# Expert phase of the sync engine: block loads issued further ahead, block stores delayed by the pipeline lag

A Trainium2 kernel in raw Bass, reviewed for correctness before it was run.

## The reference

~~~python
import numpy as np
import jax
import jax.numpy as jnp
def _softmax(x, axis=-1):
    return jax.nn.softmax(x, axis=axis)
def _gelu(x):
    return jax.nn.gelu(x, approximate=True)
def _silu(x):
    return jax.nn.silu(x)
def _sigmoid(x):
    return jax.nn.sigmoid(x)
def _layernorm(x, axis=-1, eps=1e-05):
    m = jnp.mean(x, axis=axis, keepdims=True)
    v = jnp.var(x, axis=axis, keepdims=True)
    return (x - m) / jnp.sqrt(v + eps)
def _scatter_add(tgt, idx, src, axis=0):
    return tgt.at[idx].add(src)
def _segment_sum(src, seg, n):
    return jax.ops.segment_sum(src, seg, n)
kernel_name = 'mk_macaron_d1_jaxref_r8_60652c'
def setup_inputs(seed: int=0):
    np.random.seed(seed)
    _w = jnp.asarray
    def _L0_attn_setup():
        import jax, jax.numpy as jnp
        import numpy as np
        B, S, D = (4, 256, 128)
        key = jax.random.key(seed)
        k1, k2, k3, k4 = jax.random.split(key, 4)
        x = jax.random.normal(k1, (B, S, D), dtype=jnp.float32)
        Qw = jax.random.normal(k2, (D, D), dtype=jnp.float32) / 40
        Kw = jax.random.normal(k3, (D, D), dtype=jnp.float32) / 40
        Vw = jax.random.normal(k4, (D, D), dtype=jnp.float32) / 40
        return {'x': x, 'Qw': Qw, 'Kw': Kw, 'Vw': Vw}
    _L0_attn_in = _L0_attn_setup()
    def _L0_ffn_setup():
        import jax, jax.numpy as jnp
        import numpy as np
        B, S, D, H, E = (2, 256, 128, 512, 8)
        key = jax.random.key(seed)
        k0, k1, k2, k3 = jax.random.split(key, 4)
        x = jax.random.normal(k0, (B, S, D), dtype=jnp.float32)
        router_w = jax.random.normal(k1, (E, D), dtype=jnp.float32) * 0.02
        w1 = jax.random.normal(k2, (E, D, H), dtype=jnp.float32) * 0.02
        w2 = jax.random.normal(k3, (E, H, D), dtype=jnp.float32) * 0.02
        return {'x': x, 'router_w': router_w, 'w1': w1, 'w2': w2}
    _L0_ffn_in = _L0_ffn_setup()
    _d = {'L0_attn_x': _L0_attn_in['x'], 'L0_attn_Qw': _L0_attn_in['Qw'], 'L0_attn_Kw': _L0_attn_in['Kw'], 'L0_attn_Vw': _L0_attn_in['Vw'], 'L0_ffn_router_w': _L0_ffn_in['router_w'], 'L0_ffn_w1': _L0_ffn_in['w1'], 'L0_ffn_w2': _L0_ffn_in['w2']}
    _x0 = _d['L0_attn_x']
    _d['L0_attn_x'] = jax.random.normal(jax.random.fold_in(jax.random.key(seed), 1), (4, 512, 128), dtype=_x0.dtype)
    del _x0
    return _d
def reference(L0_attn_x, L0_attn_Qw, L0_attn_Kw, L0_attn_Vw, L0_ffn_router_w, L0_ffn_w1, L0_ffn_w2):
    def _L0_attn_ref(x, Qw, Kw, Vw):
        import jax, jax.numpy as jnp
        import numpy as np
        B, S, D = (4, 256, 128)
        Q = x @ Qw
        K = x @ Kw
        V = x @ Vw
        d = x.shape[-1]
        S_len = x.shape[-2]
        mask = jnp.where(jnp.tril(jnp.ones((S_len, S_len), dtype=x.dtype)) == 0, -jnp.inf, 0.0).astype(x.dtype)
        scores = jnp.einsum('bqd,bkd->bqk', Q, K) / jnp.sqrt(jnp.asarray(d, x.dtype))
        scores = scores + mask
        attn = jax.nn.softmax(scores, axis=-1)
        return jnp.einsum('bqk,bkd->bqd', attn, V)
    def _L0_ffn_ref(x, router_w, w1, w2):
        import jax, jax.numpy as jnp
        import numpy as np
        B, S, D, H, E = (2, 256, 128, 512, 8)
        b, s, d = x.shape
        e = router_w.shape[0]
        xf = x.reshape(-1, d)
        probs = jax.nn.softmax(xf @ router_w.T, axis=-1)
        topv, topi = jax.lax.top_k(probs, 2)
        topv = topv / (topv.sum(axis=-1, keepdims=True) + 1e-09)
        cw = (jax.nn.one_hot(topi, e, dtype=xf.dtype) * topv[..., None]).sum(axis=1)
        h = jax.nn.gelu(jnp.einsum('td,edh->teh', xf, w1), approximate=False)
        y = jnp.einsum('teh,ehd->ted', h, w2)
        out = jnp.einsum('te,ted->td', cw, y)
        return out.reshape(b, s, d)
    x = L0_attn_x
    x = x + 0.5 * _L0_ffn_ref(_layernorm(x, axis=-1), L0_ffn_router_w, L0_ffn_w1, L0_ffn_w2)
    x = x + _L0_attn_ref(_layernorm(x, axis=-1), L0_attn_Qw, L0_attn_Kw, L0_attn_Vw)
    x = x + 0.5 * _L0_ffn_ref(_layernorm(x, axis=-1), L0_ffn_router_w, L0_ffn_w1, L0_ffn_w2)
    return x
_drawn_inputs = setup_inputs
def setup_inputs(seed=0):
    import zlib
    import numpy as np
    out = dict(_drawn_inputs(seed))
    spreads = {}
    factors = {'L0_attn_Qw': 8.0, 'L0_attn_Kw': 8.0}
    for name, (base, spread) in spreads.items():
        noise = np.random.default_rng([zlib.crc32(name.encode()), seed]).standard_normal(out[name].shape)
        drawn = base * np.exp(spread * noise) if base else spread * noise
        out[name] = jnp.asarray(drawn.astype(out[name].dtype))
    for name, factor in factors.items():
        out[name] = (out[name] * factor).astype(out[name].dtype)
    return out
~~~

## The kernel before

This version passed the check below.

~~~python
from contextlib import ExitStack
import concourse.bass as bass
from concourse import mybir
F32 = mybir.dt.float32
F32R = mybir.dt.float32r
BF16 = mybir.dt.bfloat16
I32 = mybir.dt.int32
ALU = mybir.AluOpType
ACT = mybir.ActivationFunctionType
AX = mybir.AxisListType.X
P = 128
D = 128
H = 512
E = 8
TOP = 2
BATCH, SEQ = 4, 512
TILES = BATCH * SEQ // P
GROUPS = 2
GT = TILES // GROUPS
HALF = GT // 2
HC = H // P
MAX_BLOCKS = (GT * P * TOP + (P - 1) * E) // P
LAG = 3
UNROLL = 4
LOOPS = (MAX_BLOCKS - LAG) // UNROLL
assert LOOPS * UNROLL + LAG == MAX_BLOCKS
LN_EPS = 1e-5
TOPK_EPS = 1e-9
SCORE_SCALE = float(D) ** -0.5
MASKED = -3.0e38
RSQRT_MAGIC = float(0x5F3759DF)
NEWTON_STEPS = 3
def macaron(nc, x, q_w, k_w, v_w, router_w, w1, w2, out):
    with ExitStack() as ctx:
        def sb(name, shape, dt=F32):
            return ctx.enter_context(nc.sbuf_tensor(name, shape, dt))
        def sem(name):
            return ctx.enter_context(nc.semaphore(name))
        slots_in = [nc.dram_tensor(f"slots_in{g}", (MAX_BLOCKS * P, D), F32).ap() for g in range(GROUPS)]
        slots_out = [nc.dram_tensor(f"slots_out{g}", (MAX_BLOCKS * P, D), F32).ap() for g in range(GROUPS)]
        w1_raw, w2_raw = sb("w1_raw", [P, E, H]), sb("w2_raw", [P, E, HC, D])
        w1_hi, w1_lo = sb("w1_hi", [P, E * H], F32R), sb("w1_lo", [P, E * H], F32R)
        w2_hi, w2_lo = sb("w2_hi", [P, E * H], F32R), sb("w2_lo", [P, E * H], F32R)
        qw, kw, vw = sb("qw", [P, D]), sb("kw", [P, D]), sb("vw", [P, D])
        router_rows, router_T = sb("router_rows", [E, D]), sb("router_T", [P, E])
        ident, ident16 = sb("ident", [P, P]), sb("ident16", [P, P], BF16)
        before16 = sb("before16", [P, P], BF16)
        ones16 = sb("ones16", [P, P], BF16)
        causal16 = sb("causal16", [P, P], BF16)
        rev_e = sb("rev_e", [P, E])
        block_floor = sb("block_floor", [P, E, GT])
        block_no = sb("block_no", [1, MAX_BLOCKS, E - 1])
        zeros = sb("zeros", [P, MAX_BLOCKS * D])
        xs = sb("xs", [P, TILES, D])
        xn = [sb(f"xn{g}", [P, GT, D]) for g in range(GROUPS)]
        stats, moments = sb("stats", [P, GT, 6]), sb("moments", [P, GT, 2])
        var_eps, rstd, newton = sb("var_eps", [P, GT]), sb("rstd", [P, GT]), sb("newton", [P, GT])
        half_bits = sb("half_bits", [P, GT], I32)
        nT = sb("nT", [P, 2, HALF * P])
        logit, shifted, expd = sb("logit", [P, GT, E]), sb("shifted", [P, GT, E]), sb("expd", [P, GT, E])
        key, logit2, work = sb("key", [P, GT, E]), sb("logit2", [P, GT, E]), sb("work", [P, GT, E])
        pick1, pick2 = sb("pick1", [P, GT, E]), sb("pick2", [P, GT, E])
        picked16 = sb("picked16", [P, GT, E], BF16)
        top, best = sb("top", [P, GT]), sb("best", [P, GT])
        prob1, prob2, den = sb("prob1", [P, GT]), sb("prob2", [P, GT]), sb("den", [P, GT])
        gate = [sb(f"gate{g}", [P, TOP, GT]) for g in range(GROUPS)]
        over = sb("over", [P, E, GT])
        n_blocks, last_block, first_block = sb("n_blocks", [P, E]), sb("last_block", [P, E]), sb("first_block", [P, E])
        slot = sb("slot", [P, GT, E])
        slot_f = sb("slot_f", [P, TOP, GT])
        slot_of = [sb(f"slot_of{g}", [P, TOP, GT], I32) for g in range(GROUPS)]
        past = sb("past", [1, MAX_BLOCKS, E - 1])
        expert_f = sb("expert_f", [1, MAX_BLOCKS])
        expert_at = [sb(f"expert_at{g}", [1, MAX_BLOCKS], I32) for g in range(GROUPS)]
        xb = [sb(f"xb{k}", [P, D]) for k in range(UNROLL)]
        xT_hi = [sb(f"xT_hi{k}", [P, P], F32R) for k in range(2)]
        xT_lo = [sb(f"xT_lo{k}", [P, P], F32R) for k in range(2)]
        act = [sb(f"act{k}", [P, H]) for k in range(2)]
        aT_hi = [sb(f"aT_hi{k}", [P, H], F32R) for k in range(2)]
        aT_lo = [sb(f"aT_lo{k}", [P, H], F32R) for k in range(2)]
        yb = [sb(f"yb{k}", [P, D]) for k in range(UNROLL)]
        y_rows = [sb(f"y_rows{g}", [P, GT, TOP, D]) for g in range(GROUPS)]
        QT, KT, V = sb("QT", [P, SEQ]), sb("KT", [P, SEQ]), sb("V", [P, HALF, D])
        probs = [sb(f"probs{k}", [P, SEQ]) for k in range(2)]
        probs_T = sb("probs_T", [P, SEQ])
        neg_max, exp_bias = sb("neg_max", [P, TILES]), sb("exp_bias", [P, TILES])
        row_sum, row_inv = sb("row_sum", [P, TILES]), sb("row_inv", [P, TILES])
        bank = [ctx.enter_context(nc.psum_tensor(f"bank{k}", [P, 512], F32)) for k in range(8)]
        xT_ps, h_ps, aT_ps, y_ps = bank[0:2], bank[2:4], bank[4:6], bank[6:8]
        nT_ps = bank[0:2]
        logit_ps, rank_ps, count_ps, router_ps = bank[2], bank[3], bank[4], bank[5]
        q_ps, k_ps, v_ps, s_ps, pT_ps, o_ps = bank[2], bank[3], bank[4], bank[5:7], bank[7], bank[0:2]
        x_in = [sem(f"x_in{g}") for g in range(GROUPS)]
        router_in, attn_w_in, w1_in, w2_in = sem("router_in"), sem("attn_w_in"), sem("w1_in"), sem("w2_in")
        consts, zeros_set, slots_zeroed = sem("consts"), sem("zeros_set"), sem("slots_zeroed")
        router_T_ps, router_T_sb = sem("router_T_ps"), sem("router_T_sb")
        w_hi_done, w_lo_done = sem("w_hi_done"), sem("w_lo_done")
        dve_step = sem("dve_step")
        normed, nT_written, nT_copied, nT_used = sem("normed"), sem("nT_written"), sem("nT_copied"), sem("nT_used")
        shifted_ready, expd_ready = sem("shifted_ready"), sem("expd_ready")
        picked_ready, ranked, routed = sem("picked_ready"), sem("ranked"), sem("routed")
        scattered = [sem(f"scattered{g}") for g in range(GROUPS)]
        gathered = [[sem(f"gathered{g}_{t}") for t in range(GT)] for g in range(GROUPS)]
        x_loaded = [sem(f"x_loaded{k}") for k in range(UNROLL)]
        y_stored = [sem(f"y_stored{k}") for k in range(UNROLL)]
        xT_ready, xhi_ready, xlo_ready = sem("xT_ready"), sem("xhi_ready"), sem("xlo_ready")
        h_ready, act_ready, aT_ready = sem("h_ready"), sem("act_ready"), sem("aT_ready")
        ahi_ready, alo_ready, y_ready, y_copied = sem("ahi_ready"), sem("alo_ready"), sem("y_ready"), sem("y_copied")
        q_written, k_written = sem("q_written"), sem("k_written")
        q_copied, k_copied, v_copied = sem("q_copied"), sem("k_copied"), sem("v_copied")
        scored, bias_ready, exped = sem("scored"), sem("bias_ready"), sem("exped")
        pT_written, pT_copied, o_written, attended = sem("pT_written"), sem("pT_copied"), sem("o_written"), sem("attended")
        combined, out_stored = sem("combined"), sem("out_stored")
        block = ctx.enter_context(nc.Block())
        NORM_OF_ROUTE = [0, 1, 3, 5]
        NORM_OF_ATTEND = [2, 4]
        def group_tiles(g):
            return range(g * GT, (g + 1) * GT)
        def nth(c, i):
            return c + UNROLL * i
        def uses(c, i):
            return c // UNROLL + 1 + i
        def run_steps(eng, p, step):
            base = p * MAX_BLOCKS
            for s in range(LAG):
                step([L for L in range(LAG + 1) if s - L >= 0], base + s, s, 0)
            with eng.Fori(0, LOOPS) as i:
                for j in range(UNROLL):
                    step(list(range(LAG + 1)), base + LAG + j, LAG + j, i)
            for s in range(MAX_BLOCKS, MAX_BLOCKS + LAG):
                step([L for L in range(LAG + 1) if s - L < MAX_BLOCKS], base + s, s, 0)
        @block.sync
        def _(sp):
            x_tiles = x.rearrange("b (t p) d -> p (b t) d", p=P)
            for g in range(GROUPS):
                for h in range(2):
                    t0 = g * GT + h * HALF
                    sp.dma_start(xs[:, t0:t0 + HALF, :], x_tiles[:, t0:t0 + HALF, :]).then_inc(x_in[g], 16)
                if g == 0:
                    sp.dma_start(router_rows[:], router_w).then_inc(router_in, 16)
            for e in range(0, E, 2):
                sp.dma_start(w1_raw[:, e:e + 2, :], w1[e:e + 2].rearrange("e d h -> d e h")).then_inc(w1_in, 16)
            for e in range(0, E, 2):
                sp.dma_start(w2_raw[:, e:e + 2], w2[e:e + 2].rearrange("e (c p) d -> p e c d", p=P)).then_inc(w2_in, 16)
            for dst, src in ((qw, q_w), (kw, k_w), (vw, v_w)):
                sp.dma_start(dst[:], src).then_inc(attn_w_in, 16)
            def load(g, b, c, i):
                k = c % UNROLL
                if c >= UNROLL:
                    sp.wait_ge(xT_ready, nth(c, i) - UNROLL + 1)
                sp.dma_start(xb[k][:], slots_in[g][bass.ds(b * P, P), :]).then_inc(x_loaded[k], 16)
            def store(g, b, c, i):
                k = c % UNROLL
                sp.wait_ge(y_copied, nth(c, i) + 1)
                sp.dma_start(slots_out[g][bass.ds(b * P, P), :], yb[k][:]).then_inc(y_stored[k], 16)
            def expert_phase(p):
                g = p % GROUPS
                base = p * MAX_BLOCKS
                sp.wait_ge(scattered[g], 16 * TOP * GT * (p // GROUPS + 1))
                for b in range(UNROLL):
                    load(g, b, base + b, 0)
                with sp.Fori(0, LOOPS - 1) as i:
                    for j in range(UNROLL):
                        store(g, j + UNROLL * i, base + j, i)
                        load(g, j + UNROLL * (i + 1), base + j + UNROLL, i)
                for b in range(UNROLL * (LOOPS - 1), MAX_BLOCKS):
                    store(g, b, base + b, 0)
                    if b + UNROLL < MAX_BLOCKS:
                        load(g, b + UNROLL, base + b + UNROLL, 0)
            for p in range(2 * GROUPS):
                expert_phase(p)
            o_tiles = out.rearrange("b (t p) d -> p (b t) d", p=P)
            for g in range(GROUPS):
                for h in range(2):
                    t0 = g * GT + h * HALF
                    sp.wait_ge(combined, (GROUPS + g) * GT + (h + 1) * HALF)
                    sp.dma_start(o_tiles[:, t0:t0 + HALF, :], xs[:, t0:t0 + HALF, :]).then_inc(out_stored, 16)
            sp.wait_ge(out_stored, 16 * 2 * GROUPS)
        @block.gpsimd
        def _(pool):
            pool.memset(zeros[:], 0.0).then_inc(zeros_set, 1)
            pool.memset(ident[:], 0.0).then_inc(consts, 1)
            pool.memset(ident16[:], 0.0).then_inc(consts, 1)
            pool.memset(before16[:], 1.0).then_inc(consts, 1)
            pool.memset(ones16[:], 1.0).then_inc(consts, 1)
            pool.memset(causal16[:], 0.0).then_inc(consts, 1)
            pool.wait_ge(consts, 5)
            for m in (ident, ident16):
                pool.affine_select(out=m[:], in_=m[:], compare_op=ALU.not_equal, fill=1.0, base=0,
                                   pattern=[[-1, P]], channel_multiplier=1).then_inc(consts, 1)
            pool.affine_select(out=before16[:], in_=before16[:], compare_op=ALU.is_gt, fill=0.0, base=0,
                               pattern=[[1, P]], channel_multiplier=-1).then_inc(consts, 1)
            pool.affine_select(out=causal16[:], in_=causal16[:], compare_op=ALU.is_ge, fill=MASKED, base=0,
                               pattern=[[-1, P]], channel_multiplier=1).then_inc(consts, 1)
            pool.iota(rev_e[:], [[-1, E]], base=E, channel_multiplier=0,
                      allow_small_or_imprecise_dtypes=True).then_inc(consts, 1)
            pool.iota(block_floor[:], [[0, E], [P, GT]], base=0, channel_multiplier=0,
                      allow_small_or_imprecise_dtypes=True).then_inc(consts, 1)
            pool.iota(block_no[:], [[1, MAX_BLOCKS], [0, E - 1]], base=0, channel_multiplier=0,
                      allow_small_or_imprecise_dtypes=True).then_inc(consts, 1)
            pool.wait_ge(zeros_set, 1)
            for g in range(GROUPS):
                pool.dma_start(slots_in[g].rearrange("(p n) d -> p (n d)", p=P), zeros[:]).then_inc(slots_zeroed, 16)
            pool.wait_ge(slots_zeroed, 16 * GROUPS)
            def scatter(r):
                g = r % GROUPS
                pool.wait_ge(routed, r + 1)
                for t in range(GT):
                    for k in range(TOP):
                        pool.indirect_dma_start(
                            slots_in[g], bass.IndirectOffsetOnAxis(ap=slot_of[g][:, k, t:t + 1], axis=0),
                            xn[g][:, t, :], None).then_inc(scattered[g], 16)
            def gather(p):
                g = p % GROUPS
                for k in range(UNROLL):
                    done = len([G for G in range((p + 1) * MAX_BLOCKS) if G % UNROLL == k])
                    pool.wait_ge(y_stored[k], 16 * done)
                for t in range(GT):
                    for k in range(TOP):
                        pool.indirect_dma_start(
                            y_rows[g][:, t, k, :], None, slots_out[g],
                            bass.IndirectOffsetOnAxis(ap=slot_of[g][:, k, t:t + 1], axis=0)
                        ).then_inc(gathered[g][t], 16)
            scatter(0)
            scatter(1)
            gather(0)
            gather(1)
            scatter(2)
            scatter(3)
            gather(2)
            gather(3)
        @block.scalar
        def _(sc):
            def copy_nT(n, h):
                idx = 2 * n + h
                sc.wait_ge(nT_written, idx + 1)
                if idx >= 2:
                    sc.wait_ge(nT_used, idx - 1)
                nc.scalar.copy(nT[:, h, :], nT_ps[h][:]).then_inc(nT_copied, 1)
            def route(r):
                for h in range(2):
                    copy_nT(NORM_OF_ROUTE[r], h)
                sc.wait_ge(shifted_ready, r + 1)
                nc.scalar.activation(expd[:], shifted[:], ACT.Exp).then_inc(expd_ready, 1)
            def split_weights():
                for src, dst, arrived in ((w1_raw[:].rearrange("p e h -> p (e h)"), w1_hi, w1_in),
                                          (w2_raw[:].rearrange("p e c d -> p (e c d)"), w2_hi, w2_in)):
                    sc.wait_ge(arrived, 16 * E // 2)
                    for q in range(4):
                        part = slice(q * E * H // 4, (q + 1) * E * H // 4)
                        nc.scalar.copy(dst[:, part], src[:, part]).then_inc(w_hi_done, 1)
            def expert_step(stages, c, b, i):
                if 1 in stages:
                    G, k = nth(c - 1, i), (c - 1) % 2
                    sc.wait_ge(h_ready, G + 1)
                    if c - 1 >= 2:
                        sc.wait_ge(aT_ready, G - 1)
                    nc.scalar.activation(act[k][:], h_ps[k][:], ACT.Gelu).then_inc(act_ready, 1)
                if 2 in stages:
                    G, k = nth(c - 2, i), (c - 2) % 2
                    sc.wait_ge(aT_ready, G + 1)
                    if c - 2 >= 2:
                        sc.wait_ge(y_ready, G - 1)
                    nc.scalar.copy(aT_hi[k][:], aT_ps[k][:]).then_inc(ahi_ready, 1)
            def attend(a):
                for h in range(2):
                    copy_nT(NORM_OF_ATTEND[a], h)
                for h in range(2):
                    B = 2 * a + h
                    sc.wait_ge(q_written, B + 1)
                    if B:
                        sc.wait_ge(scored, HALF * B)
                    nc.scalar.copy(QT[:], q_ps[:]).then_inc(q_copied, 1)
                    sc.wait_ge(nT_used, 2 * NORM_OF_ATTEND[a] + h + 1)
                    if B:
                        sc.wait_ge(o_written, HALF * B)
                    nc.scalar.copy(V[:].rearrange("p t d -> p (t d)"), v_ps[:]).then_inc(v_copied, 1)
                    def soften(i):
                        Q, w = HALF * B + i, (i + 1) * P
                        sc.wait_ge(bias_ready, Q + 1)
                        if Q >= 2:
                            sc.wait_ge(pT_written, Q - 1)
                        nc.scalar.activation(probs[Q % 2][:, 0:w], s_ps[Q % 2][:, 0:w], ACT.Exp,
                                             bias=exp_bias[:, Q:Q + 1], scale=SCORE_SCALE,
                                             accum_out=row_sum[:, Q:Q + 1]).then_inc(exped, 1)
                    def copy_pT(i):
                        Q, w = HALF * B + i, (i + 1) * P
                        sc.wait_ge(pT_written, Q + 1)
                        if Q:
                            sc.wait_ge(o_written, Q)
                        nc.scalar.copy(probs_T[:, 0:w], pT_ps[:, 0:w]).then_inc(pT_copied, 1)
                    soften(0)
                    for i in range(HALF):
                        if i + 1 < HALF:
                            soften(i + 1)
                        copy_pT(i)
            sc.wait_ge(router_T_ps, 1)
            nc.scalar.copy(router_T[:], router_ps[:, 0:E]).then_inc(router_T_sb, 1)
            route(0)
            route(1)
            split_weights()
            run_steps(sc, 0, expert_step)
            run_steps(sc, 1, expert_step)
            attend(0)
            route(2)
            attend(1)
            route(3)
            run_steps(sc, 2, expert_step)
            run_steps(sc, 3, expert_step)
        @block.vector
        def _(dve):
            v = nc.vector
            steps = [0]
            def then(ins):
                ins.then_inc(dve_step, 1)
                steps[0] += 1
                dve.wait_ge(dve_step, steps[0])
                return ins
            def normalise(n, g):
                t0 = g * GT
                for t in range(GT):
                    last = v.bn_stats(stats[:, t, :], xs[:, t0 + t, :])
                then(last)
                for t in range(GT):
                    last = v.bn_aggr(moments[:, t, :], stats[:, t, :])
                then(last)
                then(v.tensor_scalar(var_eps[:], moments[:, :, 1], LN_EPS, None, ALU.add))
                then(v.tensor_scalar(half_bits[:], var_eps[:].bitcast(I32), 1, None, ALU.logical_shift_right))
                then(v.tensor_scalar(rstd[:].bitcast(I32), half_bits[:], -1.0, RSQRT_MAGIC, ALU.mult, ALU.add))
                for _ in range(NEWTON_STEPS):
                    then(v.tensor_tensor(newton[:], rstd[:], rstd[:], ALU.mult))
                    then(v.scalar_tensor_tensor(newton[:], newton[:], -0.5, var_eps[:], ALU.mult, ALU.mult))
                    then(v.scalar_tensor_tensor(rstd[:], newton[:], 1.5, rstd[:], ALU.add, ALU.mult))
                for t in range(GT):
                    v.tensor_scalar(xn[g][:, t, :], xs[:, t0 + t, :], moments[:, t, 0:1], rstd[:, t:t + 1],
                                    ALU.subtract, ALU.mult).then_inc(normed, 1)
            def per_tile(a):
                return a[:].unsqueeze(2).to_broadcast([P, GT, E])
            def pick(scores, chosen):
                then(v.tensor_reduce(top[:], scores[:], AX, ALU.max))
                then(v.tensor_tensor(key[:], scores[:], per_tile(top), ALU.is_equal))
                then(v.tensor_tensor(key[:], key[:], rev_e[:].unsqueeze(1).to_broadcast([P, GT, E]), ALU.mult))
                then(v.tensor_reduce(best[:], key[:], AX, ALU.max))
                then(v.tensor_tensor(chosen[:], key[:], per_tile(best), ALU.is_equal))
            def route(r):
                g, n = r % GROUPS, NORM_OF_ROUTE[r]
                normalise(n, g)
                dve.wait_ge(nT_used, 2 * n + 2)
                then(v.tensor_copy(logit[:], logit_ps[:, 0:GT * E].rearrange("p (t e) -> p t e", e=E)))
                then(v.tensor_reduce(top[:], logit[:], AX, ALU.max))
                v.tensor_tensor(shifted[:], logit[:], per_tile(top), ALU.subtract).then_inc(shifted_ready, 1)
                dve.wait_ge(shifted_ready, r + 1)
                pick(logit, pick1)
                then(v.scalar_tensor_tensor(logit2[:], pick1[:], MASKED, logit[:], ALU.mult, ALU.add))
                pick(logit2, pick2)
                v.tensor_tensor(picked16[:], pick1[:], pick2[:], ALU.add).then_inc(picked_ready, 1)
                dve.wait_ge(expd_ready, r + 1)
                then(v.tensor_reduce(den[:], expd[:], AX, ALU.add))
                then(v.reciprocal(prob1[:], den[:]))
                then(v.tensor_tensor(work[:], expd[:], pick2[:], ALU.mult))
                then(v.tensor_reduce(prob2[:], work[:], AX, ALU.add))
                then(v.tensor_tensor(prob2[:], prob2[:], prob1[:], ALU.mult))
                then(v.scalar_tensor_tensor(den[:], prob1[:], TOPK_EPS, prob2[:], ALU.add, ALU.add))
                then(v.reciprocal(den[:], den[:]))
                then(v.scalar_tensor_tensor(gate[g][:, 0, :], prob1[:], 0.5, den[:], ALU.mult, ALU.mult))
                then(v.scalar_tensor_tensor(gate[g][:, 1, :], prob2[:], 0.5, den[:], ALU.mult, ALU.mult))
                dve.wait_ge(ranked, r + 1)
                then(v.tensor_tensor(over[:], count_ps[:, 0:E].unsqueeze(2).to_broadcast([P, E, GT]),
                                     block_floor[:], ALU.is_gt))
                then(v.tensor_reduce(n_blocks[:], over[:], AX, ALU.add))
                then(v.tensor_tensor_scan(last_block[:], n_blocks[:], n_blocks[:], 0.0, ALU.add, ALU.bypass))
                then(v.tensor_tensor(first_block[:], last_block[:], n_blocks[:], ALU.subtract))
                then(v.scalar_tensor_tensor(
                    slot[:], first_block[:].unsqueeze(1).to_broadcast([P, GT, E]), float(P),
                    rank_ps[:, 0:GT * E].rearrange("p (t e) -> p t e", e=E), ALU.mult, ALU.add))
                for k, chosen in enumerate((pick1, pick2)):
                    then(v.tensor_tensor(work[:], slot[:], chosen[:], ALU.mult))
                    then(v.tensor_reduce(slot_f[:, k, :], work[:], AX, ALU.add))
                then(v.tensor_copy(slot_of[g][:], slot_f[:]))
                then(v.tensor_tensor(past[:], block_no[:],
                                     last_block[0:1, 0:E - 1].unsqueeze(1).to_broadcast([1, MAX_BLOCKS, E - 1]),
                                     ALU.is_ge))
                then(v.tensor_reduce(expert_f[:], past[:], AX, ALU.add))
                v.tensor_scalar(expert_at[g][:], expert_f[:], float(H), None, ALU.mult).then_inc(routed, 1)
            def split_weights():
                part_no = 0
                for src, hi, lo in ((w1_raw[:].rearrange("p e h -> p (e h)"), w1_hi, w1_lo),
                                    (w2_raw[:].rearrange("p e c d -> p (e c d)"), w2_hi, w2_lo)):
                    for q in range(4):
                        part = slice(q * E * H // 4, (q + 1) * E * H // 4)
                        part_no += 1
                        dve.wait_ge(w_hi_done, part_no)
                        v.tensor_tensor(lo[:, part], src[:, part], hi[:, part].bitcast(F32),
                                        ALU.subtract).then_inc(w_lo_done, 1)
            def expert_step(stages, c, b, i):
                if 0 in stages:
                    G, k = nth(c, i), c % 2
                    dve.wait_ge(xT_ready, G + 1)
                    if c >= 2:
                        dve.wait_ge(h_ready, G - 1)
                    v.tensor_copy(xT_hi[k][:], xT_ps[k][:, 0:P]).then_inc(xhi_ready, 1)
                    dve.wait_ge(xhi_ready, G + 1)
                    v.tensor_tensor(xT_lo[k][:], xT_ps[k][:, 0:P], xT_hi[k][:].bitcast(F32),
                                    ALU.subtract).then_inc(xlo_ready, 1)
                if 2 in stages:
                    G, k = nth(c - 2, i), (c - 2) % 2
                    dve.wait_ge(ahi_ready, G + 1)
                    if c - 2 >= 2:
                        dve.wait_ge(y_ready, G - 1)
                    v.tensor_tensor(aT_lo[k][:], aT_ps[k][:], aT_hi[k][:].bitcast(F32),
                                    ALU.subtract).then_inc(alo_ready, 1)
                if 3 in stages:
                    c3 = c - 3
                    G, k = nth(c3, i), c3 % UNROLL
                    dve.wait_ge(y_ready, G + 1)
                    if c3 >= UNROLL:
                        dve.wait_ge(y_stored[k], 16 * (uses(c3, i) - 1))
                    v.tensor_copy(yb[k][:], y_ps[c3 % 2][:, 0:D]).then_inc(y_copied, 1)
            def combine(p):
                g = p % GROUPS
                for t in range(GT):
                    tile = xs[:, g * GT + t, :]
                    dve.wait_ge(gathered[g][t], 16 * TOP * (p // GROUPS + 1))
                    then(v.scalar_tensor_tensor(tile, y_rows[g][:, t, 0, :], gate[g][:, 0, t:t + 1], tile,
                                                ALU.mult, ALU.add))
                    v.scalar_tensor_tensor(tile, y_rows[g][:, t, 1, :], gate[g][:, 1, t:t + 1], tile,
                                           ALU.mult, ALU.add).then_inc(combined, 1)
                dve.wait_ge(combined, (p + 1) * GT)
            def attend(a):
                normalise(NORM_OF_ATTEND[a], a)
                for h in range(2):
                    B = 2 * a + h
                    dve.wait_ge(k_written, B + 1)
                    if B:
                        dve.wait_ge(scored, HALF * B)
                    v.tensor_copy(KT[:], k_ps[:]).then_inc(k_copied, 1)
                    def maxima(i):
                        Q, w = HALF * B + i, (i + 1) * P
                        dve.wait_ge(scored, Q + 1)
                        then(v.reduce_max(neg_max[:, Q:Q + 1], s_ps[Q % 2][:, 0:w], AX, negate=True))
                        v.tensor_scalar(exp_bias[:, Q:Q + 1], neg_max[:, Q:Q + 1], SCORE_SCALE, None,
                                        ALU.mult).then_inc(bias_ready, 1)
                    def finish(i):
                        Q = HALF * B + i
                        dve.wait_ge(exped, Q + 1)
                        then(v.reciprocal(row_inv[:, Q:Q + 1], row_sum[:, Q:Q + 1]))
                        dve.wait_ge(o_written, Q + 1)
                        v.scalar_tensor_tensor(xs[:, Q, :], o_ps[Q % 2][:, 0:D], row_inv[:, Q:Q + 1],
                                               xs[:, Q, :], ALU.mult, ALU.add).then_inc(attended, 1)
                    maxima(0)
                    for i in range(HALF):
                        if i + 1 < HALF:
                            maxima(i + 1)
                        finish(i)
                dve.wait_ge(attended, GT * (a + 1))
            dve.wait_ge(consts, 12)
            dve.wait_ge(x_in[0], 32)
            route(0)
            dve.wait_ge(x_in[1], 32)
            route(1)
            split_weights()
            run_steps(dve, 0, expert_step)
            run_steps(dve, 1, expert_step)
            dve.wait_ge(scattered[0], 16 * TOP * GT)
            combine(0)
            attend(0)
            route(2)
            dve.wait_ge(scattered[1], 16 * TOP * GT)
            combine(1)
            attend(1)
            route(3)
            run_steps(dve, 2, expert_step)
            run_steps(dve, 3, expert_step)
            combine(2)
            combine(3)
        @block.tensor
        def _(pe):
            def transpose_normed(n, g):
                for h in range(2):
                    idx = 2 * n + h
                    if idx >= 2:
                        pe.wait_ge(nT_copied, idx - 1)
                    for t in range(HALF):
                        pe.wait_ge(normed, n * GT + h * HALF + t + 1)
                        mm = nc.tensor.transpose(nT_ps[h][:, t * P:(t + 1) * P], xn[g][:, h * HALF + t, :], ident[:])
                    mm.then_inc(nT_written, 1)
            def route(r):
                g, n = r % GROUPS, NORM_OF_ROUTE[r]
                transpose_normed(n, g)
                if r:
                    pe.wait_ge(routed, r)
                for h in range(2):
                    pe.wait_ge(nT_copied, 2 * n + h + 1)
                    for t in range(HALF):
                        c = (h * HALF + t) * E
                        mm = nc.tensor.matmul(logit_ps[:, c:c + E], nT[:, h, t * P:(t + 1) * P], router_T[:],
                                              start=True, stop=True)
                    mm.then_inc(nT_used, 1)
                pe.wait_ge(picked_ready, r + 1)
                flat = picked16[:].rearrange("p t e -> p (t e)")
                nc.tensor.matmul(rank_ps[:, 0:GT * E], before16[:], flat, start=True, stop=True,
                                 skip_group_check=True)
                for k in range(1, GT):
                    nc.tensor.matmul(rank_ps[:, k * E:GT * E], ones16[:], flat[:, 0:(GT - k) * E],
                                     start=False, stop=True, skip_group_check=True)
                for t in range(GT):
                    mm = nc.tensor.matmul(count_ps[:, 0:E], ones16[:], picked16[:, t, :], start=(t == 0), stop=(t == GT - 1))
                mm.then_inc(ranked, 1)
            def expert_phase(p):
                g = p % GROUPS
                def expert_of(b, i):
                    return pe.value_load(expert_at[g][0:1, bass.ds(b + UNROLL * i, 1)],
                                         min_val=0, max_val=(E - 1) * H)
                def step(stages, c, s, i):
                    if 0 in stages:
                        G, k = nth(c, i), c % 2
                        pe.wait_ge(x_loaded[c % UNROLL], 16 * uses(c, i))
                        if c >= 2:
                            pe.wait_ge(xlo_ready, G - 1)
                        nc.tensor.transpose(xT_ps[k][:, 0:P], xb[c % UNROLL][:], ident[:]).then_inc(xT_ready, 1)
                    if 1 in stages:
                        c1 = c - 1
                        G, k = nth(c1, i), c1 % 2
                        at = expert_of(s - 1, i)
                        pe.wait_ge(xlo_ready, G + 1)
                        if c1 >= 2:
                            pe.wait_ge(act_ready, G - 1)
                        hi, lo = w1_hi[:, bass.ds(at, H)], w1_lo[:, bass.ds(at, H)]
                        nc.tensor.matmul(h_ps[k][:], xT_hi[k][:], hi, start=True, stop=False)
                        nc.tensor.matmul(h_ps[k][:], xT_hi[k][:], lo, start=False, stop=False)
                        nc.tensor.matmul(h_ps[k][:], xT_lo[k][:], hi, start=False, stop=True).then_inc(h_ready, 1)
                    if 2 in stages:
                        c2 = c - 2
                        G, k = nth(c2, i), c2 % 2
                        pe.wait_ge(act_ready, G + 1)
                        if c2 >= 2:
                            pe.wait_ge(alo_ready, G - 1)
                        for q in range(HC):
                            mm = nc.tensor.transpose(aT_ps[k][:, q * P:(q + 1) * P], act[k][:, q * P:(q + 1) * P], ident[:])
                        mm.then_inc(aT_ready, 1)
                    if 3 in stages:
                        c3 = c - 3
                        G, k = nth(c3, i), c3 % 2
                        at = expert_of(s - 3, i)
                        pe.wait_ge(alo_ready, G + 1)
                        if c3 >= 2:
                            pe.wait_ge(y_copied, G - 1)
                        for q in range(HC):
                            part = slice(q * P, (q + 1) * P)
                            hi, lo = w2_hi[:, bass.ds(at + q * P, D)], w2_lo[:, bass.ds(at + q * P, D)]
                            nc.tensor.matmul(y_ps[k][:, 0:D], aT_hi[k][:, part], hi, start=(q == 0), stop=False)
                            nc.tensor.matmul(y_ps[k][:, 0:D], aT_hi[k][:, part], lo, start=False, stop=False)
                            mm = nc.tensor.matmul(y_ps[k][:, 0:D], aT_lo[k][:, part], hi, start=False, stop=(q == HC - 1))
                        mm.then_inc(y_ready, 1)
                run_steps(pe, p, step)
            def attend(a):
                n = NORM_OF_ATTEND[a]
                transpose_normed(n, a)
                pe.wait_ge(nT_copied, 2 * n + 2)
                for h in range(2):
                    B = 2 * a + h
                    if B:
                        pe.wait_ge(v_copied, B)
                        pe.wait_ge(k_copied, B)
                    nc.tensor.matmul(q_ps[:], qw[:], nT[:, h, :], start=True, stop=True).then_inc(q_written, 1)
                    nc.tensor.matmul(k_ps[:], kw[:], nT[:, h, :], start=True, stop=True).then_inc(k_written, 1)
                    for t in range(HALF):
                        mm = nc.tensor.matmul(v_ps[:, t * D:(t + 1) * D], nT[:, h, t * P:(t + 1) * P], vw[:],
                                              start=True, stop=True)
                    mm.then_inc(nT_used, 1)
                    def score(i):
                        Q, w = HALF * B + i, (i + 1) * P
                        if Q >= 2:
                            pe.wait_ge(exped, Q - 1)
                        nc.tensor.matmul(s_ps[Q % 2][:, 0:w], QT[:, i * P:(i + 1) * P], KT[:, 0:w], start=True, stop=True,
                                         skip_group_check=True)
                        nc.tensor.matmul(s_ps[Q % 2][:, i * P:w], ident16[:], causal16[:], start=False, stop=True,
                                         skip_group_check=True).then_inc(scored, 1)
                    def mix(i):
                        Q = HALF * B + i
                        pe.wait_ge(exped, Q + 1)
                        if Q:
                            pe.wait_ge(pT_copied, Q)
                        for j in range(i + 1):
                            mm = nc.tensor.transpose(pT_ps[:, j * P:(j + 1) * P], probs[Q % 2][:, j * P:(j + 1) * P], ident[:])
                        mm.then_inc(pT_written, 1)
                        pe.wait_ge(pT_copied, Q + 1)
                        pe.wait_ge(v_copied, B + 1)
                        if Q >= 2:
                            pe.wait_ge(attended, Q - 1)
                        for j in range(i + 1):
                            mm = nc.tensor.matmul(o_ps[Q % 2][:, 0:D], probs_T[:, j * P:(j + 1) * P], V[:, j, :],
                                                  start=(j == 0), stop=(j == i))
                        mm.then_inc(o_written, 1)
                    pe.wait_ge(q_copied, B + 1)
                    pe.wait_ge(k_copied, B + 1)
                    score(0)
                    for i in range(HALF):
                        if i + 1 < HALF:
                            score(i + 1)
                        mix(i)
            pe.wait_ge(consts, 12)
            pe.wait_ge(router_in, 16)
            nc.tensor.transpose(router_ps[:, 0:E], router_rows[:], ident[0:E, 0:E]).then_inc(router_T_ps, 1)
            pe.wait_ge(router_T_sb, 1)
            route(0)
            route(1)
            pe.wait_ge(routed, 2)
            pe.wait_ge(w_lo_done, 8)
            expert_phase(0)
            expert_phase(1)
            pe.wait_ge(y_copied, 2 * MAX_BLOCKS)
            pe.wait_ge(attn_w_in, 48)
            attend(0)
            pe.wait_ge(attended, GT)
            route(2)
            pe.wait_ge(routed, 3)
            attend(1)
            pe.wait_ge(attended, 2 * GT)
            route(3)
            pe.wait_ge(routed, 4)
            expert_phase(2)
            expert_phase(3)
_INS = ['L0_attn_x', 'L0_attn_Qw', 'L0_attn_Kw', 'L0_attn_Vw', 'L0_ffn_router_w', 'L0_ffn_w1', 'L0_ffn_w2']
def kernel(**inputs):
    import numpy as _np
    import concourse.bacc as _bacc
    from concourse import mybir as _mybir
    from concourse.bass_utils import run_bass_kernel_spmd as _run
    nc = _bacc.Bacc("TRN2", target_bir_lowering=False, num_devices=1)
    arrays, args = {}, []
    for name in _INS:
        a = _np.ascontiguousarray(inputs[name])
        arrays[f"in_{name}"] = a
        args.append(nc.dram_tensor(f"in_{name}", a.shape, _mybir.dt.from_np(a.dtype), kind="ExternalInput").ap())
    out = nc.dram_tensor("out", inputs['L0_attn_x'].shape, _mybir.dt.float32, kind="ExternalOutput").ap()
    macaron(nc, *args, out)
    r = _run(nc, [arrays], core_ids=[0])
    return r.results[0]["out"]
~~~

## The change

The sync queue used to issue the store of block b before the load of block b+4, so the next load waited for the whole four-stage expert pipeline. The new schedule follows the compute engines' step numbering. In step b it first loads block b+4, as soon as block b has been transposed out of its `xb` slot, and then stores block b-3, whose result appears in the same step. Loads therefore run about three blocks earlier, and the HBM latency hides behind the expert matmuls.

~~~diff
--- before.py
+++ after.py
@@ -158,16 +158,20 @@
                 base = p * MAX_BLOCKS
                 sp.wait_ge(scattered[g], 16 * TOP * GT * (p // GROUPS + 1))
                 for b in range(UNROLL):
                     load(g, b, base + b, 0)
+                def step(b, i):
+                    if b + UNROLL < MAX_BLOCKS:
+                        load(g, b + UNROLL + UNROLL * i, base + b + UNROLL, i)
+                    if b >= LAG:
+                        store(g, b - LAG + UNROLL * i, base + b - LAG, i)
+                for b in range(LAG):
+                    step(b, 0)
                 with sp.Fori(0, LOOPS - 1) as i:
                     for j in range(UNROLL):
-                        store(g, j + UNROLL * i, base + j, i)
-                        load(g, j + UNROLL * (i + 1), base + j + UNROLL, i)
-                for b in range(UNROLL * (LOOPS - 1), MAX_BLOCKS):
-                    store(g, b, base + b, 0)
-                    if b + UNROLL < MAX_BLOCKS:
-                        load(g, b + UNROLL, base + b + UNROLL, 0)
+                        step(LAG + j, i)
+                for b in range(LAG + UNROLL * (LOOPS - 1), MAX_BLOCKS + LAG):
+                    step(b, 0)
             for p in range(2 * GROUPS):
                 expert_phase(p)
             o_tiles = out.rearrange("b (t p) d -> p (b t) d", p=P)
             for g in range(GROUPS):
~~~

## The check

The check is the build for the chip, then a run in the instruction-level simulator with its race detector on. The run must end, and the outputs must be finite and agree with the reference within bounds. The ways it can end:

A. it passes
B. a data race: two accesses to the same memory (SBUF, PSUM or DRAM) that nothing orders, a PSUM bank conflict among them
C. a semaphore race: a wait that different increments can meet, or an increment or clear that is not ordered with a wait and can change what the wait sees
D. deadlock or hang: instructions wait on each other for ever, whether the build finds the cycle, the simulator stops, or the run times out
E. NaN or inf turns up in an output or on the way
F. wrong values: finite, but they differ from the reference by more than the check allows
G. a read of memory that was never written or still holds another tile's data, or an access out of bounds
H. the build refuses the kernel: no space, an operand or instruction that the hardware rules do not allow, or a check of the builder such as low-precision accumulation
I. the chip stops the program with an error

## The review, before the run

Constants: `MAX_BLOCKS` = 3064 // 128 = 23, `LAG` = 3, `UNROLL` = 4, `LOOPS` = 5. Only the SP program changes.

**Coverage.** The prefix loads 0..3. `step(0..2, 0)` loads 4, 5, 6 and stores nothing because of `if b >= LAG`. The loop runs i = 0..3, j = 0..3. It loads 7+j+4i, which is 7..22, and stores j+4i, which is 0..15. The tail is `range(19, 26)`: 19+4 is not below 23, so it loads nothing, and it stores 16..22. Each block is loaded once and stored once, in increasing order. The largest load offset is 22·128, so the slice ends at 2944, the size of `slots_in`.

**Indices.** The load passes row `b + UNROLL + UNROLL * i` and `c = base + b + UNROLL`, so `nth(c, i)` equals base plus the row. The store passes `b - LAG` in both places. The slot `c % UNROLL` does not depend on i.

**`xb[k]` reuse.** SP writes it and PE reads it. The load of G waits `xT_ready >= G - 3`, which means the transpose of G-4, the slot's last reader, is complete. That PE transpose itself waited on `x_loaded[k]`, so only one load per semaphore is in flight. Block G+4's increments cannot satisfy the wait for block G. The DMA page of the Trainium skill warns about two DMAs in flight sharing one semaphore; that case does not arise here.

**`yb[k]` reuse.** DVE writes it after `y_stored[k] >= 16 * (uses - 1)`. SP reads it after `y_copied >= G + 1`. Both waits are unchanged, so increments on `y_stored[k]` stay serial. The pool's `gather` totals still count 23 stores per phase.

**Deadlock, the first doubt.** SP is in order, and a load now stands ahead of each store. SP step b needs T(b), the transpose of b, for its load, then C(b-3), the `yb` copy of b-3, for its store.
- T(b) needs load b (SP step b-4) and xlo(b-2).
- It also needs PE step b-1, whose stage 3 waits for C(b-6). C(b-6) needs store b-10, issued in SP step b-7.
- C(b-3) needs Y(b-3) from PE step b, and store b-7, issued in SP step b-4.

Every dependency points to an earlier SP step, so no cycle exists. At a phase end SP waits for C(22), which PE's drain steps produce without another load. Phase 1's first loads then wait for `xT_ready` 20..23, already reached.

**Lost throttle, the place deserving the least trust.** Before, load G+4 implied C(G), which could have hidden a missing wait. Each buffer was checked without that edge:
- `xT_ps`: PE waits `xlo_ready >= G-1`. `xT_hi`/`xT_lo`: DVE waits `h_ready >= G-1`.
- `h_ps`: PE waits `act_ready >= G-1`. `act`: ACT waits `aT_ready >= G-1`.
- `aT_ps`: PE waits `alo_ready >= G-1`, and alo follows ahi, so both readers are done and never read the bank together.
- `aT_hi`/`aT_lo`: both writers wait `y_ready >= G-1`.
- `y_ps`: PE waits `y_copied >= G-1`.

Each two-deep buffer has its own guard, so more overlap exposes nothing. ACT and DVE use separate banks or are ordered through `ahi_ready`.

**DRAM.** Loads still follow the full `scattered[g]` count. `scatter(2)` rewrites `slots_in[0]` after `routed >= 3`. That follows `combine(0)`, `gathered`, `y_stored` and hence every phase-0 load. `slots_out[0]` is rewritten in phase 2 only after the `scattered[0]` wait, which follows the same chain. Group 1 is alike.

**Build.** Loop expressions have the same form as before, an integer plus `UNROLL * i`. The body still has 8 DMAs and 8 waits. The Python conditions in `step` and `load` test plain integers.

**Numerics.** No arithmetic, shape or dtype changes, and each block sees the same data.

Chances: A 94%, B 1.5%, C 1%, D 1.5%, E 0.2%, F 0.8%, G 0.4%, H 0.5%, I 0.1%.

Forecast: A

## The result

The version failed with a data race.

~~~text
RaceCondition: Single-core race (core 0)
WRITE(yb0) without proper synchronization with prior op READ(yb0) that updates y_stored0 to 16, but this WRITE only waited on y_stored0 >= 0. The prior op is SDMA packets on HWDGE queue of SP (qSPDynamicHW) engines 0,1,2,3,4,5,6,7,8,9,10,11,12,13,14,15 (#24 on engine 0).
Prior Instruction I-107 :  SP DMACopy out=[dt.float32@slots_out0_set:R[SP_tmp_105][[128, 128], [1, 128]], R64[SP_bcreg1_lo:SP_bcreg1_hi]] in=[dt.float32@yb0_set:[[128, 128], [1, 128]], R64[SP_bcreg1_lo:SP_bcreg1_hi]] queue=qSPDynamicHW mode=Copy oob_is_err=True cce_op=AluOpType.bypass single_packet=False ant_dge_precooked=True  update:S[y_stored0]+=16
Current Instruction I-1747 : DVE TensorCopy wait:S[y_ready]>=R[DVE_tmp_1744] out=[dt.float32@yb0_set:[[128, 128], [1, 128]]] in=[dt.float32@bank6_set:[[512, 128], [1, 128]]]  update:S[y_copied]++1
~~~

## The repair

A later version passed the same check. Against the failing version:

~~~diff
--- before.py
+++ after.py
@@ -22,8 +22,9 @@
 MAX_BLOCKS = (GT * P * TOP + (P - 1) * E) // P
 LAG = 3
 UNROLL = 4
-LOOPS = (MAX_BLOCKS - LAG) // UNROLL
-assert LOOPS * UNROLL + LAG == MAX_BLOCKS
+HEAD = LAG + UNROLL
+LOOPS = (MAX_BLOCKS - HEAD) // UNROLL
+assert LOOPS * UNROLL + HEAD == MAX_BLOCKS
 LN_EPS = 1e-5
 TOPK_EPS = 1e-9
 SCORE_SCALE = float(D) ** -0.5
@@ -122,11 +123,11 @@
             return c // UNROLL + 1 + i
         def run_steps(eng, p, step):
             base = p * MAX_BLOCKS
-            for s in range(LAG):
-                step([L for L in range(LAG + 1) if s - L >= 0], base + s, s, 0)
+            for s in range(HEAD):
+                step([L for L in range(LAG + 1) if s >= L], base + s, s, 0)
             with eng.Fori(0, LOOPS) as i:
                 for j in range(UNROLL):
-                    step(list(range(LAG + 1)), base + LAG + j, LAG + j, i)
+                    step(list(range(LAG + 1)), base + HEAD + j, HEAD + j, i)
             for s in range(MAX_BLOCKS, MAX_BLOCKS + LAG):
                 step([L for L in range(LAG + 1) if s - L < MAX_BLOCKS], base + s, s, 0)
         @block.sync
@@ -164,12 +165,12 @@
                         load(g, b + UNROLL + UNROLL * i, base + b + UNROLL, i)
                     if b >= LAG:
                         store(g, b - LAG + UNROLL * i, base + b - LAG, i)
-                for b in range(LAG):
+                for b in range(HEAD):
                     step(b, 0)
                 with sp.Fori(0, LOOPS - 1) as i:
                     for j in range(UNROLL):
-                        step(LAG + j, i)
-                for b in range(LAG + UNROLL * (LOOPS - 1), MAX_BLOCKS + LAG):
+                        step(HEAD + j, i)
+                for b in range(HEAD + UNROLL * (LOOPS - 1), MAX_BLOCKS + LAG):
                     step(b, 0)
             for p in range(2 * GROUPS):
                 expert_phase(p)
~~~

## Which parts matter

Each of these was run through the same check:

- only the part of the repair at lines 25 to 26 (from `LOOPS = (MAX_BLOCKS - LAG) // UNROLL`) of the failing version: failed with a data race, as before
- the repair without its part at lines 125 to 129 (from `for s in range(LAG):`) of the failing version: failed with a data race, as before
- the repair without its part at lines 167 to 167 (from `for b in range(LAG):`) of the failing version: deadlocked ("DeadlockException: Deadlock detected! / simulate(): machine quiescent with 5 timeline(s) still parked — deadlock: /   core 0 I-1091: parked on SemWait { wait: SyncWait { sync_type: semaphore, id: 152, ant_name: Some("h_ready"), wait_mode: sem_ge_reg, wait_value: None, wait_reg: Some("Activation_tmp_1087") }, receive_overhead_ns: 4 }")
- the repair without its part at lines 171 to 172 (from `step(LAG + j, i)`) of the failing version: failed with a data race ("RaceCondition: Single-core race (core 0) / WRITE(xb3) without proper synchronization with prior op READ(xb3) which is PE instruction #159, but this WRITE is only synchronized with PE instructions through #158. The current op is SDMA packets on HWDGE queue of SP (qSPDynamicHW) engines 0,1,2,3,4,5,6,7,8,9,10,11,12,13,14,15 (#31 on engine 0). / Prior Instruction I-3669 :  PE Matmult wait:S[xlo_ready]>=R[PE_tmp_3666] out=[dt.float32@bank1_set:[[512, 128], [1, 128]]] in=[dt.float32@ident_set:[[128, 128], [1, 128]], dt.float32@xb3_set:[[128, 128], [1, 128]]] s")

## Why

**The fault.** The wait that protects `yb` is missing from the compute loop of phase 0. `run_steps` emits the loop body once, as `step(list(range(LAG + 1)), base + LAG + j, LAG + j, i)`. Stage 3 of the DVE step therefore sees `c3 = c - 3 = base + j`. The guard `if c3 >= UNROLL:` is a Python test on that trip-zero number. In phase 0, `base` is 0 and `c3` is 0 to 3, so `dve.wait_ge(y_stored[k], 16 * (uses(c3, i) - 1))` is emitted for no slot. Trips 1 to 4 then write blocks 4 to 19 into `yb` slots already used, with no wait on the store. In later phases `base` is at least 23 and the wait is there.

The kernel before had the same gap and passed. Its SP loop issued `store(g, j + UNROLL * i, base + j, i)` and then the load of the block four further on. Block 4's copy needs block 4's transpose, which waits for the full `x_loaded` count of a load queued behind store 0. Both DMAs cover 128 partitions on the same queue and 16 engines. A finished load thus implied that store 0 had read `yb0`. That this is how the checker saw it is an inference, but it fits the pass.

**How the change exposes it.** SP step s now loads s+4 and then stores s-3, so store 0 follows load 7. Block 4's copy follows PE step 7, whose newest input is load 7. The first load behind store 0 is load 8, which is needed only from PE step 8. Nothing orders the copy after the store's read.

The packet numbers agree. On engine 0, the inputs take #0 to #15 (4 of x, 1 router, 4+4+3 weights), loads 0 to 6 take #16 to #22, load 7 is #23 and store 0 is #24. The message names #24, whose completion brings `y_stored0` to 16, and a DVE copy from `bank6` that "only waited on y_stored0 >= 0". That copy waits on a register value, so it sits in the loop. It is slot 0, and the first write to `yb0` after store 0 is trip 1, block 4.

**The repair.** The cure is the change in `run_steps`. The first seven steps are peeled and the loop starts at `base + HEAD + j`, so `c3` is at least 4 and the wait is emitted. Its value at `c3 = 4` is 16·(1+i), which is store 0 on trip 0. The peeled copies of blocks 0 to 3 are first uses. This is a real ordering, not a silenced check. Without this part the same race returns. With only `HEAD`, `LOOPS` and the assert it also returns.

The SP lines do not cure the race. `LOOPS` drops from 5 to 4 and SP's loop uses it; SP's own head, loop and tail must match each other.
- With the SP head left at `range(LAG)`, steps 3 to 6 are skipped, and with them loads 7 to 10 and stores 0 to 3. In SP's code the next load is of row 11, waiting for `xT_ready` 8. PE's transpose of block 7 must supply that, and it waits for `x_loaded[3]` to reach 32, which no issued load can bring. The Activation wait on `h_ready` that the tool prints is downstream of this.
- With the loop left at `step(LAG + j, i)`, row 7 is loaded again. Counting on, this is #31, the packet named in the `xb3` race.

Writing `s >= L` for `s - L >= 0` changes nothing.

A smaller repair, not run: emit the DVE wait without the `if`. Its value is then 16·i in the phase 0 loop.

The same trip-zero tests also drop waits on `aT_ps`, `aT_hi`, `aT_lo` (at j = 0) and `y_ps` (j = 0 and 1). By reading, other waits imply these. The kernel before passed with them absent, but no run isolates them here.

## On a chip

Yes, it could do harm: nothing in the code makes the DVE copy of block 4 wait until the store of block 0 has read `yb0`, so a late store would write block 4's rows into block 0's place in `slots_out0`. The Trainium skill's page "DMA: Bandwidth & Descriptors" makes the completion semaphore the ordering an author has, and here the copies in the phase 0 loop do not wait on it. How often the store would be late enough is not shown.

## The review in hindsight

The step that went wrong is "DVE writes it after `y_stored[k] >= 16 * (uses - 1)`", followed by "Both waits are unchanged". The wait was taken as present on every trip. Putting the loop's first `c` into its guard shows otherwise: phase 0, c = 3 + j, c3 = j, and `if c3 >= UNROLL:` is false for all four slots.

The review came close. "Before, load G+4 implied C(G), which could have hidden a missing wait" names a lost edge, though the one that mattered is that the older order also put load G+4 behind store G's read of `yb`. The list that follows covers the two-deep buffers and leaves out `yb`, the one SBUF buffer of the expert pipeline with a DMA reader. It also quotes waits such as `y_copied >= G-1` as unconditional, while `if c3 >= 2:` drops that one for j = 0 and 1 in phase 0. "Each two-deep buffer has its own guard" was therefore not checked against the guards.

The review remarked that Python conditions "in `step` and `load` test plain integers" but used this only for the build. The same remark applied to the guards in `expert_step` finds the fault. The coverage and deadlock arguments about SP's new schedule were not contradicted by the run.

## What to carry to other kernels

When a hardware loop body is emitted once, evaluate every Python `if` around a wait with the trip-zero index. A guard meant to skip the first use skips all trips if the loop starts inside the first uses, so peel the loop until every such guard is true.
When DMAs on one queue are reordered, ask which buffer's reuse was ordered only by the old position in that queue, and find its explicit wait in the emitted loop. When a loop count is shared, check that each engine's own head, body and tail still cover every step exactly once.
